# Embedding lookup, two-layer compressed interaction network and dense ranking head

A Trainium2 kernel in raw Bass, and a series of changes to it. Each change is traced through the code, then its result is given.

The kernel handles 2048 samples as 16 tiles of 128. GpSimd gathers 39 embedding rows per sample into `emb`, and SP stores them to the DRAM buffer `xt` and loads them back as rotated field-major copies in `x_copy`. VectorE multiplies pairs of copies into the four-place ring `blocks`, and TensorE reduces each product with the folded weights `w_pairs` into the PSUM tensor `hidden`. ScalarE and VectorE rearrange the hidden rows into `gst`, from which TensorE forms Gram blocks, the final sums and a three-layer dense head. Every engine runs its own instruction stream, and counted semaphores alone order the buffers between engines and DMAs.

## The inputs

The reference program's inputs, by name, type and shape:

~~~text
dense_ctx: float32 [2048, 16]
ids: int32 [2048, 39]
tbl_0: float32 [1000, 32]
tbl_1: float32 [125000, 32]
tbl_2: float32 [12500, 32]
tbl_3: float32 [1250, 32]
tbl_4: float32 [1000, 32]
tbl_5: float32 [1250, 32]
tbl_6: float32 [125000, 32]
tbl_7: float32 [125000, 32]
tbl_8: float32 [1250, 32]
tbl_9: float32 [1250, 32]
tbl_10: float32 [1000, 32]
tbl_11: float32 [125000, 32]
tbl_12: float32 [1250, 32]
tbl_13: float32 [1000, 32]
tbl_14: float32 [125000, 32]
tbl_15: float32 [125000, 32]
tbl_16: float32 [1000, 32]
tbl_17: float32 [125000, 32]
tbl_18: float32 [1250, 32]
tbl_19: float32 [12500, 32]
tbl_20: float32 [1250, 32]
tbl_21: float32 [1250, 32]
tbl_22: float32 [1250, 32]
tbl_23: float32 [12500, 32]
tbl_24: float32 [12500, 32]
tbl_25: float32 [1250, 32]
tbl_26: float32 [1000, 32]
tbl_27: float32 [1250, 32]
tbl_28: float32 [1000, 32]
tbl_29: float32 [1000, 32]
tbl_30: float32 [12500, 32]
tbl_31: float32 [1250, 32]
tbl_32: float32 [12500, 32]
tbl_33: float32 [1250, 32]
tbl_34: float32 [1000, 32]
tbl_35: float32 [1000, 32]
tbl_36: float32 [1000, 32]
tbl_37: float32 [1250, 32]
tbl_38: float32 [1250, 32]
W_top1: float32 [208, 512]
b_top1: float32 [512]
W_top2: float32 [512, 256]
b_top2: float32 [256]
W_top3: float32 [256, 1]
L0_rec_W1: float32 [1521, 128]
L0_rec_W2: float32 [2496, 128]
~~~

## The kernel

This version passes the check below.

~~~python
from contextlib import ExitStack
import concourse.bass as bass
from concourse import mybir
F32 = mybir.dt.float32
BF16 = mybir.dt.bfloat16
I32 = mybir.dt.int32
ALU = mybir.AluOpType
ACT = mybir.ActivationFunctionType
P = 128
F = 39
D = 32
Q = 4
HID = 64
HALF_HID = HID // 2
FIN1 = 64
CONV2 = 128
B = 2048
TILES = B // P
CHUNKS = 2 * TILES
PAIRS = TILES // 2
PLACES = 32
HALF = PLACES // 2
SAMPLES = HALF * Q
SLICE = HALF * D
COLS = Q * SLICE
THIRDS = 3
ROWS = THIRDS * F
PRODUCTS = [(0, 4), (0, 1), (0, 2), (1, 2), (0, 3), (1, 3), (2, 3)]
STEPS = len(PRODUCTS)
LAST = STEPS - 1
W1T = -(-F * F // P)
W1LAST = F * F - (W1T - 1) * P
FH = -(-F // 2)
SLOT = 32
TOP = F - SLOT
F1A = -(-F // 4)
F1B = -(-TOP // 4)
F1 = F1A + F1B
GS = HID + F
GM = Q * F
GROUPS = [3, 3, 2]
SPREAD = 2 * sum(GROUPS[:2])
DENSE = 16
PARTS = [slice(0, 19), slice(19, 32), slice(32, F)]
T1 = 512
T2 = 256
ROTATION = [(0, 0, 0), (1, 2, 5), (4, 10, 12), (15, 19, 18)]
LEFT, = set(range(1, F // 2 + 1)) - {min((ROTATION[v][g] - ROTATION[u][g]) % F, (ROTATION[u][g] - ROTATION[v][g]) % F)
                                     for u, v in PRODUCTS if v < 4 for g in range(THIRDS)}
ROTATION.append((0, LEFT))
COPIES = len(ROTATION)
AGAIN = max(r for rs in ROTATION for r in rs)
XROWS = F + AGAIN
BANKS = 2
PAIR = [(0, 2), (1, 3)]
RING = 4
AHEAD = 3
NEMB = 2
COPY_USES = [[t for t, uv in enumerate(PRODUCTS) if u in uv] for u in range(COPIES)]
LOAD_ORDER = sorted(range(COPIES), key=lambda u: COPY_USES[u][0])
def since(count, first):
    return count >= first
def build(nc, dense, ids, tables, W_top1, b_top1, W_top2, b_top2, W_top3, W1, W2,
          fold_c, identf_c, xt, y_out):
    with ExitStack() as ctx:
        def sb(name, shape, dt):
            return ctx.enter_context(nc.sbuf_tensor(name, shape, dt))
        def sem(name):
            return ctx.enter_context(nc.semaphore(name))
        ids_tile = [sb(f"ids_tile{u}", [P, F], I32) for u in range(2)]
        emb = [sb(f"emb{u}", [P, F * D], F32) for u in range(NEMB)]
        gst = [sb(f"gst{u}", [P, PLACES, GS], F32) for u in range(2)]
        x_copy = [[sb(f"x_copy{u}_{s}", [ROWS, COLS], F32) for s in range(2 if u < 4 else 1)] for u in range(COPIES)]
        blocks = sb("blocks", [P, 2 * RING, SLICE], F32)
        xdiag = sb("xdiag", [P, HALF, GM], F32)
        arena = sb("arena", [P, (FH + F1) * 2 * P], F32)
        gram2 = arena[:, 0:FH * 2 * P].rearrange("p (h b) -> p h b", h=FH)
        gram1 = arena[:, FH * 2 * P:].rearrange("p (h b) -> p h b", h=F1)
        w_fin2 = sb("w_fin2", [P, FH, CONV2], F32)
        w_fin1 = sb("w_fin1", [P, F1, FIN1], F32)
        w_swapped = sb("w_swapped", [P, F1B, FIN1], F32)
        w_pairs = sb("w_pairs", [P, STEPS, HID + HALF_HID], F32)
        hid_high = sb("hid_high", [P, 512], F32)
        identf = sb("identf", [P, P], F32)
        fin_half = sb("fin_half", [FIN1, P], F32)
        z_conv2 = sb("z_conv2", [P, P], F32)
        z_rest = sb("z_rest", [FIN1 + DENSE, P], F32)
        dense_rows = sb("dense_rows", [P, TILES // 4, P], F32)
        wt1a = sb("wt1a", [CONV2, T1], F32)
        wt1b = sb("wt1b", [FIN1 + DENSE, T1], F32)
        wt2 = sb("wt2", [P, T1 // P, T2], F32)
        act1 = sb("act1", [P, T1 // P, P], F32)
        act2 = sb("act2", [P, T2 // P, P], F32)
        dense_in = sb("dense_in", [P, TILES, DENSE], F32)
        wt3 = sb("wt3", [P, T2 // P], F32)
        bias1 = sb("bias1", [P, T1 // P], F32)
        bias2 = sb("bias2", [P, T2 // P], F32)
        y_col = sb("y_col", [P, TILES], F32)
        y_row = sb("y_row", [TILES, P], F32)
        n_fold = W1T * STEPS * P // 2
        n_w1p = W1T * 3 * HID // 2
        fold = arena[:, 0:n_fold].bitcast(BF16).rearrange("p (t c) -> p t c", t=W1T)
        w1_parts = arena[:, n_fold:n_fold + n_w1p].bitcast(BF16).rearrange("p (s t k) -> p s t k", s=3, t=W1T)
        o = n_fold + n_w1p
        w1_in = arena[:, o:o + W1T * HID].rearrange("p (t k) -> p t k", t=W1T)
        w1_rem = arena[:, o + W1T * HID:o + 2 * W1T * HID].rearrange("p (t k) -> p t k", t=W1T)
        hidden = ctx.enter_context(nc.psum_tensor("hidden", [P, 2, BANKS, 512], F32))
        gram = ctx.enter_context(nc.psum_tensor("gram", [P, 2, 512], F32))
        fin = ctx.enter_context(nc.psum_tensor("fin", [P, 512], F32))
        fin_conv2 = fin[:, 0:P]
        fin_final1 = fin[:, P:2 * P]
        outs2 = fin[:, 2 * P:4 * P].rearrange("p (m b) -> p m b", m=T2 // P)
        misc = ctx.enter_context(nc.psum_tensor("misc", [P, 512], F32))
        outs1 = misc[:, :].rearrange("p (m b) -> p m b", m=T1 // P)
        ids_loaded = [sem(f"ids_loaded{u}") for u in range(2)]
        gathered = [[sem(f"gathered{u}_{s}") for s in range(len(PARTS))] for u in range(NEMB)]
        consts_loaded = sem("consts_loaded")
        fold_loaded = sem("fold_loaded")
        w1_loaded = sem("w1_loaded")
        fin_loaded = sem("fin_loaded")
        fin_weights = sem("fin_weights")
        mlp_loaded = sem("mlp_loaded")
        zeroed = sem("zeroed")
        w1_split = sem("w1_split")
        w_folded = sem("w_folded")
        w_ready = sem("w_ready")
        cleared = sem("cleared")
        dense_turned = sem("dense_turned")
        dense_ready = sem("dense_ready")
        xt_ready = sem("xt_ready")
        spilled = [sem(f"spilled{u}") for u in range(2)]
        copied = [[sem(f"copied{u}_{s}") for s in range(len(x_copy[u]))] for u in range(COPIES)]
        multiplied = sem("multiplied")
        hid_pairs = sem("hid_pairs")
        hid_sorted = sem("hid_sorted")
        hid_turned = sem("hid_turned")
        xdiag_ready = sem("xdiag_ready")
        gram_filled = sem("gram_filled")
        gram_out = sem("gram_out")
        fin_done = sem("fin_done")
        fin_half_out = sem("fin_half_out")
        fin_out = sem("fin_out")
        l1_done = sem("l1_done")
        l1_act = sem("l1_act")
        l2_done = sem("l2_done")
        l2_act = sem("l2_act")
        y_done = sem("y_done")
        y_copied = sem("y_copied")
        y_turned = sem("y_turned")
        y_ready = sem("y_ready")
        stored = sem("stored")
        ids_t = ids.rearrange("(t p) f -> t p f", p=P)
        block = ctx.enter_context(nc.Block())
        SPILLS = 2 * (len(PARTS) + 1)
        N_GROUPS = len(GROUPS)
        PAIRS_A_CHUNK = STEPS * BANKS
        def pairs_done(chunk, t, bank):
            return PAIRS_A_CHUNK * chunk + BANKS * t + bank + 1
        def loads_done(u, tile, k):
            return 16 * len(ROTATION[u]) * (tile + 1 if len(x_copy[u]) == 2 else 2 * tile + k + 1)
        @block.sync
        def _(sp):
            sp.dma_start(ids_tile[0][:, :], ids_t[0]).then_inc(ids_loaded[0], 16)
            sp.dma_start(ids_tile[1][:, :], ids_t[1]).then_inc(ids_loaded[1], 16)
            sp.wait_ge(zeroed, 1)
            w1_hid = W1[0:(W1T - 1) * P, 0:HID].rearrange("(t p) k -> p t k", p=P)
            sp.dma_start(w1_in[:, 0:W1T - 1, :], w1_hid).then_inc(w1_loaded, 16)
            sp.dma_start(w1_in[0:W1LAST, W1T - 1, :], W1[(W1T - 1) * P:F * F, 0:HID]).then_inc(w1_loaded, 16)
            sp.dma_start(fold, fold_c).then_inc(fold_loaded, 16)
            sp.dma_start(identf[:, :], identf_c).then_inc(consts_loaded, 16)
            sp.dma_start(dense_in[:, :, :], dense.rearrange("(t p) c -> p t c", p=P)).then_inc(consts_loaded, 16)
            sp.wait_ge(zeroed, 4)
            sp.dma_start(w_fin2[:, 0:FH - 1, :],
                         W2[0:(FH - 1) * P, :].rearrange("(h p) n -> p h n", p=P)).then_inc(fin_loaded, 16)
            sp.dma_start(w_fin2[0:HID, FH - 1, :], W2[(FH - 1) * P:F * HID, :]).then_inc(fin_loaded, 16)
            w1_fin = W1[:, HID:HID + FIN1].rearrange("(i j) k -> j i k", j=F)
            for c in range(4):
                rows = slice(c * SLOT, (c + 1) * SLOT)
                top = slice(c * SLOT, c * SLOT + TOP)
                n = len(range(c, F, 4))
                n_top = len(range(c, TOP, 4))
                sp.dma_start(w_fin1[rows, 0:n, :], w1_fin[0:SLOT, c::4, :]).then_inc(fin_loaded, 16)
                sp.dma_start(w_fin1[top, F1A:F1A + n_top, :],
                             w1_fin[SLOT:F, SLOT + c::4, :]).then_inc(fin_loaded, 16)
                sp.dma_start(w_swapped[rows, 0:n_top, :],
                             w1_fin[SLOT + c::4, 0:SLOT, :].rearrange("i j k -> j i k")).then_inc(fin_loaded, 16)
            with nc.allow_non_contiguous_dma(reason="a few hundred words"):
                sp.dma_start(wt3[:, :], W_top3.rearrange("(m p) n -> p (m n)", p=P)).then_inc(mlp_loaded, 16)
                sp.dma_start(bias1[:, :], b_top1.rearrange("(m p) -> p m", p=P)).then_inc(mlp_loaded, 16)
                sp.dma_start(bias2[:, :], b_top2.rearrange("(m p) -> p m", p=P)).then_inc(mlp_loaded, 16)
            sp.dma_start(wt1a[:, :], W_top1[FIN1:FIN1 + CONV2, :]).then_inc(mlp_loaded, 16)
            sp.dma_start(wt1b[0:FIN1, :], W_top1[0:FIN1, :]).then_inc(mlp_loaded, 16)
            sp.dma_start(wt1b[FIN1:FIN1 + DENSE, :],
                         W_top1[FIN1 + CONV2:FIN1 + CONV2 + DENSE, :]).then_inc(mlp_loaded, 16)
            sp.dma_start(wt2[:, :, :], W_top2.rearrange("(m p) n -> p m n", p=P)).then_inc(mlp_loaded, 16)
            def spill(p, u):
                tile = 2 * p + u
                if since(tile, 2):
                    for v in range(COPIES):
                        for k in range(2):
                            if k or len(x_copy[v]) == 2:
                                sp.wait_ge(copied[v][k % len(x_copy[v])], loads_done(v, tile - 2, k))
                for s, part in enumerate(PARTS):
                    sp.wait_ge(gathered[u][s], 16 * (part.stop - part.start) * (p + 1))
                    runs = [(part.start, part.stop, part.start)]
                    if s == 0:
                        runs.append((0, AGAIN, F))
                    for first, end, row in runs:
                        for h in range(2):
                            sp.dma_start(
                                xt[u, row:row + end - first, h, :].rearrange("f (s d) -> s f d", d=D),
                                emb[u][h::2, first * D:end * D].rearrange("s (f d) -> s f d", d=D),
                            ).then_inc(spilled[u], 16)
            def load_copies(p, u, k):
                chunk = 4 * p + 2 * u + k
                if k == 0:
                    sp.wait_ge(spilled[u], 16 * SPILLS * (p + 1))
                for v in LOAD_ORDER:
                    ahead = len(x_copy[v])
                    if since(chunk, ahead):
                        sp.wait_ge(multiplied, pairs_done(chunk - ahead, COPY_USES[v][-1], BANKS - 1))
                    elif v == 4 and chunk == 0:
                        sp.wait_ge(cleared, 2)
                    for g, r in enumerate(ROTATION[v]):
                        sp.dma_start(x_copy[v][k % ahead][g::THIRDS, :],
                                     xt[u, r:r + F, k, :]).then_inc(copied[v][k % ahead], 16)
            def next_ids(p, u):
                sp.wait_ge(gathered[u][len(PARTS) - 1], 16 * (PARTS[-1].stop - PARTS[-1].start) * (p + 1))
                sp.dma_start(ids_tile[u][:, :], ids_t[bass.ds(2 * p + 2 + u, 1)].rearrange("o p f -> (o p) f")
                             ).then_inc(ids_loaded[u], 16)
            def pair_body(p, last_pair):
                for u in range(2):
                    spill(p, u)
                    if not last_pair:
                        next_ids(p, u)
                    for k in range(2):
                        load_copies(p, u, k)
            pair_body(0, False)
            for p in range(1, PAIRS - 1):
                pair_body(p, False)
            pair_body(PAIRS - 1, True)
            sp.wait_ge(y_ready, 1)
            sp.dma_start(y_out.rearrange("(t p) c -> t (p c)", p=P), y_row[:, :]).then_inc(stored, 16)
            sp.wait_ge(stored, 16)
        @block.gpsimd
        def _(pool):
            def look_up(u):
                for f in range(F):
                    s = [part.start <= f < part.stop for part in PARTS].index(True)
                    pool.indirect_dma_start(
                        out=emb[u][:, f * D:(f + 1) * D], out_offset=None, in_=tables[f],
                        in_offset=bass.IndirectOffsetOnAxis(ap=ids_tile[u][:, f:f + 1], axis=0),
                    ).then_inc(gathered[u][s], 16)
                    pool.engine_nop()
            for u in range(2):
                pool.wait_ge(ids_loaded[u], 16)
                look_up(u)
            for p in range(PAIRS - 1):
                for u in range(2):
                    pool.wait_ge(ids_loaded[u], 16 * (p + 2))
                    pool.wait_ge(xt_ready, 2 * p + u + 1)
                    pool.wait_ge(spilled[u], 16 * SPILLS * (p + 1))
                    look_up(u)
        @block.tensor
        def _(pe):
            def hidden_step(k, chunk, t):
                if t == 0 and since(chunk, 2):
                    pe.wait_ge(hid_turned, 2 * chunk - 2)
                for bank in range(BANKS):
                    pe.wait_ge(multiplied, pairs_done(chunk, t, bank))
                    for c in range(2):
                        at = 2 * ((PAIRS_A_CHUNK * k + BANKS * t + bank) % RING) + c
                        mm = nc.tensor.matmul(hidden[64 * c:64 * c + 64, k % 2, bank, :],
                                              w_pairs[0:ROWS, t, bank * HALF_HID:bank * HALF_HID + HID],
                                              blocks[0:ROWS, at, :], start=(t == 0), stop=(t == LAST))
                    mm.then_inc(hid_pairs, 1)
            def gram_group(k, chunk, j):
                if j == 0:
                    pe.wait_ge(hid_turned, 2 * chunk + 2)
                if j in (0, 2):
                    pe.wait_ge(xdiag_ready, 2 * chunk + 1 + j // 2)
                group = N_GROUPS * chunk + j
                if since(group, 1):
                    pe.wait_ge(gram_out, group)
                for bank in range(2):
                    for r in range(GROUPS[j]):
                        place = 2 * sum(GROUPS[:j]) + bank * GROUPS[j] + r
                        mm = nc.tensor.matmul(gram[0:GS, bank, r * GM:(r + 1) * GM],
                                              gst[k // 2][:, 2 * place + k % 2, 0:GS],
                                              xdiag[:, place, :], start=True, stop=True)
                mm.then_inc(gram_filled, 1)
            def final_sums(tile, u, j):
                if j == 0:
                    pe.wait_ge(gram_out, 2 * N_GROUPS * (tile + 1))
                    if since(tile, 1):
                        pe.wait_ge(fin_out, 3 * tile)
                        pe.wait_ge(l2_act, tile)
                cols = slice(u * P, (u + 1) * P)
                n_all = FH + F1
                for n in range(n_all * j // 3, n_all * (j + 1) // 3):
                    if n < FH:
                        mm = nc.tensor.matmul(fin_conv2, w_fin2[:, n, :], gram2[:, n, cols],
                                              start=(n == 0), stop=(n == FH - 1))
                    else:
                        h = n - FH
                        c = h % 2
                        mm = nc.tensor.matmul(fin_final1[64 * c:64 * c + 64, :], w_fin1[:, h, :],
                                              gram1[:, h, cols], start=(h < 2), stop=(h >= F1 - 2))
                if j == 2:
                    mm.then_inc(fin_done, 1)
            def layer1(tile):
                pe.wait_ge(fin_out, 3 * (tile + 1))
                if since(tile, 1):
                    pe.wait_ge(y_copied, tile)
                for m in range(T1 // P):
                    nc.tensor.matmul(outs1[:, m, :], wt1a[:, m * P:(m + 1) * P], z_conv2[:, :], start=True, stop=False)
                    mm = nc.tensor.matmul(outs1[:, m, :], wt1b[:, m * P:(m + 1) * P], z_rest[:, :],
                                          start=False, stop=True)
                mm.then_inc(l1_done, 1)
            def layer2(tile):
                pe.wait_ge(l1_act, tile + 1)
                for m in range(T2 // P):
                    for c in range(T1 // P):
                        mm = nc.tensor.matmul(outs2[:, m, :], wt2[:, c, m * P:(m + 1) * P], act1[:, c, :],
                                              start=(c == 0), stop=(c == T1 // P - 1))
                mm.then_inc(l2_done, 1)
            def layer3(tile):
                pe.wait_ge(l2_act, tile + 1)
                for c in range(T2 // P):
                    mm = nc.tensor.matmul(misc[:, 0:1], act2[:, c, :], wt3[:, c:c + 1],
                                          start=(c == 0), stop=(c == T2 // P - 1))
                mm.then_inc(y_done, 1)
            pe.wait_ge(w1_split, 5)
            pe.wait_ge(fold_loaded, 16)
            for m in range(STEPS):
                for s in range(3):
                    for r in range(W1T):
                        mm = nc.tensor.matmul(misc[:, m * HID:(m + 1) * HID], fold[:, r, m * P:(m + 1) * P],
                                              w1_parts[:, s, r, :], start=(s == 0 and r == 0),
                                              stop=(s == 2 and r == W1T - 1))
            mm.then_inc(w_folded, 1)
            pe.wait_ge(consts_loaded, 32)
            for t in range(TILES):
                mm = nc.tensor.transpose(hidden[0:DENSE, t // 8, t // 4 % 2, (t % 4) * P:(t % 4 + 1) * P],
                                         dense_in[:, t, :], identf[:, :])
            mm.then_inc(dense_turned, 1)
            pe.wait_ge(dense_ready, 1)
            pe.wait_ge(w_ready, 2)
            def pair_body(p, first):
                for k in range(4):
                    chunk = 4 * p + k
                    for t in range(STEPS):
                        hidden_step(k, chunk, t)
                        if t in (2, 4, 6):
                            j = t // 2 - 1
                            if k or not first:
                                gram_group((k - 1) % 4, chunk - 1, j)
                            if k == 1 and not first:
                                final_sums(2 * p - 1, 1, j)
                            if k == 3:
                                if first and j == 0:
                                    pe.wait_ge(fin_weights, 1)
                                final_sums(2 * p, 0, j)
                        if not first:
                            tile = 2 * p - 2 + k // 2
                            if k % 2 == 0 and t == 4:
                                layer1(tile)
                            if k % 2 == 0 and t == 6:
                                layer2(tile)
                            if k % 2 and t == 2:
                                layer3(tile)
            pair_body(0, True)
            pe.wait_ge(mlp_loaded, 16 * 7)
            for p in range(1, PAIRS):
                pair_body(p, False)
            for j in range(N_GROUPS):
                gram_group(3, CHUNKS - 1, j)
                [layer1, layer2, layer3][j](TILES - 2)
            for j in range(3):
                final_sums(TILES - 1, 1, j)
            for layer in (layer1, layer2, layer3):
                layer(TILES - 1)
            pe.wait_ge(y_copied, TILES)
            nc.tensor.transpose(fin[0:TILES, 0:P], y_col[:, :], identf[:, :]).then_inc(y_turned, 1)
        @block.scalar
        def _(act):
            def sort_hidden(k, chunk):
                if since(chunk, 1):
                    act.wait_ge(hid_turned, 2 * chunk - 1)
                for bank in range(BANKS):
                    act.wait_ge(hid_pairs, pairs_done(chunk, LAST, bank))
                    for c in range(2):
                        q, other = 2 * c + bank, 2 * c + 1 - bank
                        op = nc.scalar.activation(hid_high[32 * q:32 * q + 32, :],
                                                  hidden[32 * other:32 * other + 32, k % 2, bank, :], ACT.Copy)
                op.then_inc(hid_sorted, 1)
                act.wait_ge(hid_sorted, 2 * chunk + 1)
                for q in (1, 3):
                    rows = slice(32 * q, 32 * q + 32)
                    op = nc.scalar.activation(hidden[rows, k % 2, 0, :], hidden[rows, k % 2, 1, :], ACT.Copy)
                op.then_inc(hid_sorted, 1)
            def spread_x(k, tile, chunk, part):
                places = slice(0, SPREAD) if part == 0 else slice(SPREAD, HALF)
                if part == 0 and k % 2 == 0:
                    act.wait_ge(xt_ready, tile + 1)
                if since(chunk, 1):
                    act.wait_ge(gram_filled, N_GROUPS * (chunk - 1) + 2 + part)
                for q in range(Q):
                    rows = slice(32 * q, 32 * q + 32)
                    op = nc.scalar.activation(
                        xdiag[rows, places, q * F:(q + 1) * F],
                        gst[k // 2][rows, 2 * places.start + k % 2:2 * places.stop:2, HID:GS], ACT.Copy)
                op.then_inc(xdiag_ready, 1)
            def gram_copy(k, tile, chunk, j):
                act.wait_ge(gram_filled, N_GROUPS * chunk + j + 1)
                if k % 2 == 0 and j == 0 and since(tile, 2):
                    act.wait_ge(fin_done, tile - 1)
                n = GROUPS[j] * Q
                col = k % 2 * HALF * Q + 2 * sum(GROUPS[:j]) * Q + k // 2 * P
                g = gram[:, :, 0:n * F].rearrange("p u (b i) -> p i u b", i=F)
                def copy(out, i, rows, last_copy=False):
                    op = nc.scalar.activation(out[:, :, col:col + 2 * n].rearrange("p h (u b) -> p h u b", u=2),
                                              g[rows, i], ACT.Copy)
                    if last_copy:
                        op.then_inc(gram_out, 1)
                copy(gram2[0:HID, :], slice(0, F, 2), slice(0, HID))
                copy(gram2[HID:P, 0:FH - 1], slice(1, F, 2), slice(0, HID))
                for c in range(4):
                    rows = slice(c * SLOT, (c + 1) * SLOT)
                    copy(gram1[rows, 0:len(range(c, F, 4))], slice(c, F, 4), slice(HID, HID + SLOT))
                    rows = slice(c * SLOT, c * SLOT + TOP)
                    copy(gram1[rows, F1A:F1A + len(range(c, TOP, 4))], slice(SLOT + c, F, 4),
                         slice(HID + SLOT, GS), last_copy=(c == 3))
            def fin_half_copy(tile):
                act.wait_ge(fin_done, tile + 1)
                nc.scalar.activation(fin_half[:, :], fin_final1[64:128, :], ACT.Copy).then_inc(fin_half_out, 1)
            def relu1(tile):
                act.wait_ge(l1_done, tile + 1)
                for m in range(T1 // P):
                    op = nc.scalar.activation(act1[:, m, :], outs1[:, m, :], ACT.Relu, bias=bias1[:, m:m + 1])
                op.then_inc(l1_act, 1)
            def relu2(tile):
                act.wait_ge(l2_done, tile + 1)
                for m in range(T2 // P):
                    op = nc.scalar.activation(act2[:, m, :], outs2[:, m, :], ACT.Relu, bias=bias2[:, m:m + 1])
                op.then_inc(l2_act, 1)
            def pair_body(p, first):
                for k in range(4):
                    chunk, tile, done = 4 * p + k, 2 * p + k // 2, 2 * p - 2 + k // 2
                    for t in range(STEPS):
                        if k % 2 == 0 and not first:
                            if t == 0:
                                fin_half_copy(done)
                            if t == 5:
                                relu1(done)
                        if t == LAST:
                            sort_hidden(k, chunk)
                        if t in (2, 4, 6) and (k or not first):
                            gram_copy((k - 1) % 4, 2 * p + (k - 1) // 2, chunk - 1, t // 2 - 1)
                        if t in (4, 6):
                            spread_x(k, tile, chunk, t // 2 - 2)
                        if k % 2 == 0 and not first and t == LAST:
                            relu2(done)
            act.wait_ge(cleared, 4)
            pair_body(0, True)
            act.wait_ge(mlp_loaded, 16 * 7)
            for p in range(1, PAIRS):
                pair_body(p, False)
            fin_half_copy(TILES - 2)
            gram_copy(3, TILES - 1, CHUNKS - 1, 0)
            relu1(TILES - 2)
            gram_copy(3, TILES - 1, CHUNKS - 1, 1)
            relu2(TILES - 2)
            gram_copy(3, TILES - 1, CHUNKS - 1, 2)
            fin_half_copy(TILES - 1)
            relu1(TILES - 1)
            relu2(TILES - 1)
        @block.vector
        def _(dve):
            def turn_x(p, u):
                tile = 2 * p + u
                for s, part in enumerate(PARTS):
                    dve.wait_ge(gathered[u][s], 16 * (part.stop - part.start) * (p + 1))
                if since(tile, 2):
                    dve.wait_ge(gram_filled, 2 * N_GROUPS * (tile - 1))
                nc.vector.transpose(gst[u][:, :, HID:GS].rearrange("p r f -> p f r"),
                                    emb[u][:, :].rearrange("p (f d) -> p f d", d=D)).then_inc(xt_ready, 1)
            def two_slices(tile, bank):
                return tile[:, :].rearrange("p (c b n) -> p c b n", c=2, b=BANKS)[:, :, bank, :]
            def multiply(p, k, t):
                chunk = 4 * p + k
                u, v = PRODUCTS[t]
                for w in (u, v):
                    if COPY_USES[w][0] == t:
                        dve.wait_ge(copied[w][k % len(x_copy[w])], loads_done(w, 2 * p + k // 2, k % 2))
                for bank in range(BANKS):
                    n = PAIRS_A_CHUNK * k + BANKS * t + bank
                    if since(chunk, 1) or n >= RING:
                        dve.wait_ge(hid_pairs, pairs_done(chunk, t, bank) - RING)
                    at = 2 * (n % RING)
                    nc.vector.tensor_tensor(blocks[0:ROWS, at:at + 2, :], two_slices(x_copy[u][k % len(x_copy[u])], bank),
                                            two_slices(x_copy[v][k % len(x_copy[v])], bank),
                                            ALU.mult).then_inc(multiplied, 1)
            def turn_hidden(k, chunk):
                for high in (1, 0):
                    dve.wait_ge(hid_sorted, 2 * chunk + 2 - high)
                    if high and since(chunk, 4):
                        dve.wait_ge(gram_filled, N_GROUPS * (chunk - 3))
                    source = hid_high[:, :] if high else hidden[:, k % 2, 0, :]
                    nc.vector.transpose(gst[k // 2][:, k % 2::2, high * HALF_HID:high * HALF_HID + HALF_HID],
                                        source.rearrange("p (r d) -> p r d", d=D)).then_inc(hid_turned, 1)
            def final_copy(tile):
                dve.wait_ge(fin_half_out, tile + 1)
                nc.vector.tensor_tensor(z_rest[0:FIN1, :], fin_final1[0:FIN1, :], fin_half[:, :],
                                        ALU.add).then_inc(fin_out, 1)
                nc.vector.tensor_scalar(z_conv2[:, :], fin_conv2, 1.0, None, ALU.mult).then_inc(fin_out, 1)
                at = tile % 4 * 32
                nc.vector.tensor_scalar(z_rest[FIN1:FIN1 + DENSE, :], dense_rows[at:at + DENSE, tile // 4, :],
                                        1.0, None, ALU.mult).then_inc(fin_out, 1)
            def y_copy(tile):
                dve.wait_ge(y_done, tile + 1)
                nc.vector.tensor_scalar(y_col[:, bass.ds(tile, 1)], misc[:, 0:1], 1.0, None,
                                        ALU.mult).then_inc(y_copied, 1)
            nc.vector.memset(w1_in[96:P, W1T - 1, :], 0.0).then_inc(zeroed, 1)
            nc.vector.memset(w_fin2[:, FH - 1, :], 0.0).then_inc(zeroed, 1)
            nc.vector.memset(w_fin1[:, :, :], 0.0).then_inc(zeroed, 1)
            nc.vector.memset(w_swapped[:, :, :], 0.0).then_inc(zeroed, 1)
            nc.vector.memset(xdiag[:, :, :], 0.0).then_inc(cleared, 1)
            nc.vector.memset(x_copy[4][0][:, :], 0.0).then_inc(cleared, 1)
            dve.wait_ge(w1_loaded, 32)
            nc.vector.tensor_copy(w1_parts[:, 0], w1_in).then_inc(w1_split, 1)
            dve.wait_ge(w1_split, 1)
            nc.vector.tensor_tensor(w1_rem, w1_in, w1_parts[:, 0], ALU.subtract).then_inc(w1_split, 1)
            dve.wait_ge(w1_split, 2)
            nc.vector.tensor_copy(w1_parts[:, 1], w1_rem).then_inc(w1_split, 1)
            dve.wait_ge(w1_split, 3)
            nc.vector.tensor_tensor(w1_in, w1_rem, w1_parts[:, 1], ALU.subtract).then_inc(w1_split, 1)
            dve.wait_ge(w1_split, 4)
            nc.vector.tensor_copy(w1_parts[:, 2], w1_in).then_inc(w1_split, 1)
            dve.wait_ge(w_folded, 1)
            folded = misc[:, 0:STEPS * HID].rearrange("p (m k) -> p m k", k=HID)
            nc.vector.tensor_copy(w_pairs[:, :, 0:HID], folded).then_inc(w_ready, 1)
            nc.vector.tensor_copy(w_pairs[:, :, HID:], folded[:, :, 0:HALF_HID]).then_inc(w_ready, 1)
            dve.wait_ge(dense_turned, 1)
            for t in range(TILES):
                op = nc.vector.tensor_copy(
                    dense_rows[t % 4 * 32:t % 4 * 32 + DENSE, t // 4, :].rearrange("p (h r q) -> p q r h", h=2, q=Q),
                    hidden[0:DENSE, t // 8, t // 4 % 2, (t % 4) * P:(t % 4 + 1) * P].rearrange("p (q r h) -> p q r h", q=Q, h=2))
            op.then_inc(dense_ready, 1)
            dve.wait_ge(w1_split, 5)
            nc.vector.memset(arena[:, 0:FH * 2 * P], 0.0).then_inc(cleared, 1)
            nc.vector.memset(arena[:, FH * 2 * P:], 0.0).then_inc(cleared, 1)
            dve.wait_ge(fin_loaded, 16 * 14)
            nc.vector.tensor_tensor(w_fin1[:, F1A - F1B:F1A, :], w_fin1[:, F1A - F1B:F1A, :], w_swapped[:, :, :],
                                    ALU.add).then_inc(fin_weights, 1)
            def pair_body(p, first, last_pair):
                for k in range(4):
                    done = 2 * p - 2 + k // 2
                    for t in range(STEPS):
                        of, step = (k, t + AHEAD) if t + AHEAD < STEPS else (k + 1, t + AHEAD - STEPS)
                        if not (last_pair and of == 4):
                            multiply(p, of, step)
                        if t == 0 and (k or not first):
                            turn_hidden((k - 1) % 4, 4 * p + k - 1)
                        if t == 3 and k % 2 == 0:
                            turn_x(p, k // 2)
                        if t == 1 and k % 2 == 0 and not first:
                            final_copy(done)
                        if t == 3 and k % 2 and not first:
                            y_copy(done)
            for t in range(AHEAD):
                multiply(0, 0, t)
            pair_body(0, True, False)
            for p in range(1, PAIRS - 1):
                pair_body(p, False, False)
            pair_body(PAIRS - 1, False, True)
            turn_hidden(3, CHUNKS - 1)
            final_copy(TILES - 2)
            y_copy(TILES - 2)
            final_copy(TILES - 1)
            y_copy(TILES - 1)
            dve.wait_ge(y_turned, 1)
            nc.vector.tensor_copy(y_row[:, :].rearrange("t (q r h) -> t q r h", q=Q, h=2),
                                  fin[0:TILES, 0:P].rearrange("t (h r q) -> t q r h", h=2, q=Q)).then_inc(y_ready, 1)
def constants():
    import numpy as np
    fold = np.zeros((W1T * P, STEPS * P), "bfloat16")
    def pair(i, j, column):
        fold[i * F + j, column] = fold[j * F + i, column] = 1
    for t, (u, v) in enumerate(PRODUCTS):
        for g in range(min(len(ROTATION[u]), len(ROTATION[v]))):
            for i in range(F):
                pair((i + ROTATION[u][g]) % F, (i + ROTATION[v][g]) % F, t * P + THIRDS * i + g)
    fold = np.ascontiguousarray(fold.reshape(W1T, P, STEPS * P).transpose(1, 0, 2))
    return fold, np.eye(P, dtype="float32")
def kernel(**inputs):
    import numpy as np
    import concourse.bacc as bacc
    from concourse.bass_utils import run_bass_kernel_spmd
    nc = bacc.Bacc("TRN2", target_bir_lowering=False, num_devices=1)
    fold, identf = constants()
    arrays = {n: np.ascontiguousarray(inputs[n]) for n in
              ["dense_ctx", "ids", *[f"tbl_{f}" for f in range(F)], "W_top1", "b_top1", "W_top2", "b_top2",
               "W_top3", "L0_rec_W1", "L0_rec_W2"]}
    arrays |= {"fold": fold, "identf": identf}
    arrays = {f"in_{n}": a for n, a in arrays.items()}
    d = {n: nc.dram_tensor(n, a.shape, mybir.dt.from_np(a.dtype), kind="ExternalInput").ap()
         for n, a in arrays.items()}
    y = nc.dram_tensor("out_y", (B, 1), F32, kind="ExternalOutput").ap()
    xt = nc.dram_tensor("xt", (2, XROWS, 2, SAMPLES * D), F32, kind="Internal").ap()
    build(nc, d["in_dense_ctx"], d["in_ids"], [d[f"in_tbl_{f}"] for f in range(F)], d["in_W_top1"], d["in_b_top1"],
          d["in_W_top2"], d["in_b_top2"], d["in_W_top3"], d["in_L0_rec_W1"], d["in_L0_rec_W2"],
          d["in_fold"], d["in_identf"], xt, y)
    r = run_bass_kernel_spmd(nc, [arrays], core_ids=[0])
    return r.results[0]["out_y"]
~~~

## The check

Each version is built for the chip and then run in the instruction-level simulator with its race detector on. The run must end, and the outputs must be finite and agree with the reference within bounds. A version can fail by a data race (a PSUM bank conflict among them), a semaphore race, a deadlock, NaN or inf, wrong values, a read of memory that it has not written, or a refusal by the build. The simulator fills memory that was never written with NaN and refuses most reads of bytes that still belong to an earlier tile.

## Change 1, to the kernel above

This one passes the check and is taken as given; a later change starts from it.

~~~diff
--- before.py
+++ after.py
@@ -251,7 +251,6 @@
                         out=emb[u][:, f * D:(f + 1) * D], out_offset=None, in_=tables[f],
                         in_offset=bass.IndirectOffsetOnAxis(ap=ids_tile[u][:, f:f + 1], axis=0),
                     ).then_inc(gathered[u][s], 16)
-                    pool.engine_nop()
             for u in range(2):
                 pool.wait_ge(ids_loaded[u], 16)
                 look_up(u)
~~~

## Change 2, to the kernel above

This one passes the check and is taken as given; a later change starts from it.

~~~diff
--- before.py
+++ after.py
@@ -68,6 +68,7 @@
         def sem(name):
             return ctx.enter_context(nc.semaphore(name))
         ids_tile = [sb(f"ids_tile{u}", [P, F], I32) for u in range(2)]
+        pause = sb("pause", [P, 64], F32)
         emb = [sb(f"emb{u}", [P, F * D], F32) for u in range(NEMB)]
         gst = [sb(f"gst{u}", [P, PLACES, GS], F32) for u in range(2)]
         x_copy = [[sb(f"x_copy{u}_{s}", [ROWS, COLS], F32) for s in range(2 if u < 4 else 1)] for u in range(COPIES)]
~~~

## Change 3, on top of change 1

~~~diff
--- before.py
+++ after.py
@@ -484,8 +484,6 @@
                     dve.wait_ge(gram_filled, 2 * N_GROUPS * (tile - 1))
                 nc.vector.transpose(gst[u][:, :, HID:GS].rearrange("p r f -> p f r"),
                                     emb[u][:, :].rearrange("p (f d) -> p f d", d=D)).then_inc(xt_ready, 1)
-            def two_slices(tile, bank):
-                return tile[:, :].rearrange("p (c b n) -> p c b n", c=2, b=BANKS)[:, :, bank, :]
             def multiply(p, k, t):
                 chunk = 4 * p + k
                 u, v = PRODUCTS[t]
@@ -496,10 +494,12 @@
                     n = PAIRS_A_CHUNK * k + BANKS * t + bank
                     if since(chunk, 1) or n >= RING:
                         dve.wait_ge(hid_pairs, pairs_done(chunk, t, bank) - RING)
-                    at = 2 * (n % RING)
-                    nc.vector.tensor_tensor(blocks[0:ROWS, at:at + 2, :], two_slices(x_copy[u][k % len(x_copy[u])], bank),
-                                            two_slices(x_copy[v][k % len(x_copy[v])], bank),
-                                            ALU.mult).then_inc(multiplied, 1)
+                    for c, q in enumerate(PAIR[bank]):
+                        cols = slice(q * SLICE, (q + 1) * SLICE)
+                        op = nc.vector.tensor_tensor(blocks[0:ROWS, 2 * (n % RING) + c, :],
+                                                     x_copy[u][k % len(x_copy[u])][:, cols],
+                                                     x_copy[v][k % len(x_copy[v])][:, cols], ALU.mult)
+                    op.then_inc(multiplied, 1)
             def turn_hidden(k, chunk):
                 for high in (1, 0):
                     dve.wait_ge(hid_sorted, 2 * chunk + 2 - high)
~~~

The change removes `two_slices` and splits each product in `multiply` into two `tensor_tensor` instructions, one per column slice named by `PAIR[bank]`, with the increment of `multiplied` on the second. Two things are to be checked: whether that one increment of `multiplied` covers the first instruction's reads of `x_copy` and write of `blocks` too, and whether `PAIR[bank]` names the same slices, in the same order, as `two_slices` selected.

Both `tensor_tensor` instructions of a bank follow the same waits on `copied` and `hid_pairs`, and they write the two different places `2 * (n % RING) + c` of `blocks`. The increment sits on the second. The Trainium skill's page "PSUM — Partial Sum Buffer" states that the VectorE queue is strict FIFO and that an update attached to an engine instruction fires on its completion. The kernel's set-up uses that order already: one `dense_ready` increment stands for sixteen copies before TensorE reuses `hidden`. So `multiplied` rises once both products are written and both reads of `x_copy` are over. It still rises 14 times per chunk, as `pairs_done` counts, for TensorE and for the reloads on SP.

`two_slices` split 2,048 columns as (c b n) with sizes 2, 2 and 512, so bank b selected slices b and 2 + b. `PAIR` is `[(0, 2), (1, 3)]`, and `enumerate` gives c = 0 to the first of each. TensorE reads place `2 * (...) + c` for the same c. The slices and their order match.

Verdict: it passes the check.

Result: the version passed the check.

## Change 4, on top of change 2

~~~diff
--- before.py
+++ after.py
@@ -86,7 +86,7 @@
         fin_half = sb("fin_half", [FIN1, P], F32)
         z_conv2 = sb("z_conv2", [P, P], F32)
         z_rest = sb("z_rest", [FIN1 + DENSE, P], F32)
-        dense_rows = sb("dense_rows", [P, TILES // 4, P], F32)
+        dense_rows = sb("dense_rows", [FIN1 + DENSE, B], F32)
         wt1a = sb("wt1a", [CONV2, T1], F32)
         wt1b = sb("wt1b", [FIN1 + DENSE, T1], F32)
         wt2 = sb("wt2", [P, T1 // P, T2], F32)
@@ -252,7 +252,6 @@
                         out=emb[u][:, f * D:(f + 1) * D], out_offset=None, in_=tables[f],
                         in_offset=bass.IndirectOffsetOnAxis(ap=ids_tile[u][:, f:f + 1], axis=0),
                     ).then_inc(gathered[u][s], 16)
-                    pool.engine_nop()
             for u in range(2):
                 pool.wait_ge(ids_loaded[u], 16)
                 look_up(u)
@@ -515,8 +514,7 @@
                 nc.vector.tensor_tensor(z_rest[0:FIN1, :], fin_final1[0:FIN1, :], fin_half[:, :],
                                         ALU.add).then_inc(fin_out, 1)
                 nc.vector.tensor_scalar(z_conv2[:, :], fin_conv2, 1.0, None, ALU.mult).then_inc(fin_out, 1)
-                at = tile % 4 * 32
-                nc.vector.tensor_scalar(z_rest[FIN1:FIN1 + DENSE, :], dense_rows[at:at + DENSE, tile // 4, :],
+                nc.vector.tensor_scalar(z_rest[FIN1:FIN1 + DENSE, :], dense_rows[FIN1:FIN1 + DENSE, bass.ds(tile * P, P)],
                                         1.0, None, ALU.mult).then_inc(fin_out, 1)
             def y_copy(tile):
                 dve.wait_ge(y_done, tile + 1)
@@ -545,7 +543,7 @@
             dve.wait_ge(dense_turned, 1)
             for t in range(TILES):
                 op = nc.vector.tensor_copy(
-                    dense_rows[t % 4 * 32:t % 4 * 32 + DENSE, t // 4, :].rearrange("p (h r q) -> p q r h", h=2, q=Q),
+                    dense_rows[FIN1:FIN1 + DENSE, t * P:(t + 1) * P].rearrange("p (h r q) -> p q r h", h=2, q=Q),
                     hidden[0:DENSE, t // 8, t // 4 % 2, (t % 4) * P:(t % 4 + 1) * P].rearrange("p (q r h) -> p q r h", q=Q, h=2))
             op.then_inc(dense_ready, 1)
             dve.wait_ge(w1_split, 5)
~~~

The change reshapes `dense_rows` to 80 partitions by `B` columns, keeps each tile's dense features on partitions 64 to 79, and drops the `engine_nop` from `look_up`. Two things are to be checked: whether the SBUF tensors, with the wider `dense_rows` and `pause`, fit in the bytes usable on a partition, and whether `final_copy` reads exactly the rows and columns of `dense_rows` that the set-up copies wrote for its tile.

`dense_rows` held 4 × 128 words, or 2,048 bytes, on a partition. With `B` columns it holds 2,048 words, or 8,192 bytes, and having 80 partitions saves nothing on the others. The tensors of the version it starts from take 205,336 bytes with `pause`, so the sum becomes 211,480. The usable room is 224 KiB less 16 KiB of scratch, or about 212,800. They fit with about 1,300 bytes left.

Set-up copy t writes partitions 64 to 79, columns `t * P:(t + 1) * P`, for all 16 tiles. `final_copy(tile)` reads partitions `FIN1:FIN1 + DENSE`, again 64 to 79, and the 128 columns from `tile * P`. The rows and columns agree, and the rearrangement inside a tile is unchanged. The read follows `fin_half_out`, which follows `fin_done`; TensorE raises that only after its wait on `dense_ready`, which follows the sixteenth copy.

The dropped `engine_nop` had no operand or semaphore. Gathers still stand behind `ids_loaded`, `xt_ready` and `spilled`, so refills of `emb` keep their order.

Verdict: it passes the check.

Result: the version passed the check.

## Change 5, on top of change 4

~~~diff
--- before.py
+++ after.py
@@ -252,6 +252,7 @@
                         out=emb[u][:, f * D:(f + 1) * D], out_offset=None, in_=tables[f],
                         in_offset=bass.IndirectOffsetOnAxis(ap=ids_tile[u][:, f:f + 1], axis=0),
                     ).then_inc(gathered[u][s], 16)
+                    pool.memset(pause[:, :], 0.0)
             for u in range(2):
                 pool.wait_ge(ids_loaded[u], 16)
                 look_up(u)
~~~

The change puts a GpSimd `memset` of the whole of `pause` to zero after each `indirect_dma_start` in `look_up`, with no semaphore attached. Two things are to be checked: whether successive memsets may write the same bytes of `pause` with no semaphore wait between them, and whether the bytes of `pause` are disjoint from every buffer that another engine or a DMA in flight reads or writes.

`look_up` issues 39 gathers, and after each one `pool.memset(pause[:, :], 0.0)` writes the same 128 × 64 words. Between the memset for f = 0 and the one for f = 1 stands only a gather, whose increment goes to `gathered[u][s]`, a semaphore that Pool never waits on. The memset has no `then_inc`, and Pool's waits on `ids_loaded`, `xt_ready` and `spilled` all stand outside the loop over f. The Trainium skill's "GPSIMD Engine Reference" says that an instruction's completion gates what waits on its semaphore and does not hold back the next Pool instruction. So the second memset writes bytes of `pause` that the first wrote, with nothing that orders the pair.

`pause` is a tensor of its own, 256 bytes per partition, and no line but its allocation and this memset names it. Its bytes are disjoint from every other buffer.

On a chip each core serves its own 16 partitions in turn and writes zeros nobody reads, so no harm follows there. The race detector still counts two unordered writes of the same bytes.

Verdict: it fails with a data race.

Result: the version failed with a data race.

~~~text
RaceCondition: Single-core race (core 0)
WRITE(pause) without proper synchronization with prior op WRITE(pause) which is Pool instruction #6, but this WRITE is only synchronized with Pool instructions through #4.
Prior Instruction I-1037 :  PL Memset out=[dt.float32@pause_set:[[64, 128], [1, 64]]] mode=Const constant=0 
Current Instruction I-1041 :  PL Memset out=[dt.float32@pause_set:[[64, 128], [1, 64]]] mode=Const constant=0 
~~~
